# A change to a kernel

A Trainium2 kernel in raw Bass. Each change is traced through the code before it is run; then its result is given, and at the end why.

## The inputs

The reference program's inputs, by name, type and shape:

~~~text
x: float32 [3125, 128]
src: int32 [103125]
dst: int32 [103125]
edge_attr_32: float32 [103125, 32]
L0_gnn_W_msg: float32 [128, 128]
L0_gnn_b_msg: float32 [128]
L0_gnn_W_att: float32 [256, 1]
L0_gnn_b_att: float32 [1]
L0_gnn_W_ih: float32 [384, 128]
L0_gnn_b_ih: float32 [384]
L0_gnn_W_hh: float32 [384, 128]
L0_gnn_b_hh: float32 [384]
L0_gnn_gamma: float32 [128]
L0_gnn_beta: float32 [128]
L2_gnn_W_self: float32 [128, 128]
L2_gnn_b_self: float32 [128]
L2_gnn_W1: float32 [128, 128]
L2_gnn_gamma1: float32 [128]
L2_gnn_beta1: float32 [128]
L2_gnn_rm1: float32 [128]
L2_gnn_rv1: float32 [128]
L2_gnn_W2: float32 [128, 128]
L2_gnn_gamma2: float32 [128]
L2_gnn_beta2: float32 [128]
L2_gnn_rm2: float32 [128]
L2_gnn_rv2: float32 [128]
L3_gnn_W_l: float32 [128, 128]
L3_gnn_W_r: float32 [128, 128]
L3_gnn_W_e: float32 [32, 128]
L3_gnn_att: float32 [8, 16]
L3_gnn_bias: float32 [128]
L3_gnn_ln1_g: float32 [128]
L3_gnn_ln1_b: float32 [128]
L3_gnn_ln2_g: float32 [128]
L3_gnn_ln2_b: float32 [128]
L3_gnn_W1: float32 [128, 256]
L3_gnn_b1: float32 [256]
L3_gnn_W2: float32 [256, 128]
L3_gnn_b2: float32 [128]
~~~

## The kernel

This version passes the check below. Parts that the changes do not touch are left out, as marked.

~~~python
from contextlib import ExitStack
import concourse.bass as bass
from concourse import mybir
F32 = mybir.dt.float32
F16 = mybir.dt.float16
BF16 = mybir.dt.bfloat16
I32 = mybir.dt.int32
I16 = mybir.dt.int16
ALU = mybir.AluOpType
ACT = mybir.ActivationFunctionType
AX = mybir.AxisListType
ENGINE = mybir.EngineType
P = 128
D = 128
HEADS = 8
CH = D // HEADS
ROW = HEADS * (CH + 1)
# ... lines 18 to 29 left out
class Shapes:
    def __init__(self, n_nodes, n_edges):
        self.n = n_nodes
        self.nb = -(-n_nodes // P)
        self.last = n_nodes - (self.nb - 1) * P
# ... lines 35 to 38 left out
        assert self.tiles % 2 == 0
# ... lines 40 to 43 left out
        assert self.cut <= 512 and self.nc <= 16384 and self.nb * self.w <= SLOT
# ... lines 45 to 47 left out
        assert self.csteps <= 2048
        self.strides = -(-self.csteps // STRIDE)
        self.groups = -(-(self.pairs + self.nb - 1) // 2)
        self.padded = -(-self.groups // 16) * 16
    def rows(self, b):
        return P if b < self.nb - 1 else self.last
# ... lines 54 to 56 left out
    def up(self, step=1):
        self.n += step
        return self.sem, step
    def at(self, value):
        return self.base + value
class Net:
    def __init__(self, nc, ctx, s, io, out):
        self.nc, self.ctx, self.s, self.io, self.out = nc, ctx, s, io, out
        self.psum = ctx.enter_context(nc.psum_tensor("psum", [P, 8, 512], F32))
# ... lines 66 to 69 left out
    def sb(self, scope, name, shape, dt=F32, side="left"):
        self.names += 1
        return scope.enter_context(self.nc.sbuf_tensor(f"{name}_{self.names}", shape, dt, side=side))
    def dram(self, name, shape, dt=F32):
        return self.nc.dram_tensor(name, shape, dt, kind="Internal").ap()
    def flag(self, name, gathers=False):
        if self.free[gathers]:
            sem, base = self.free[gathers].pop()
        else:
            self.names += 1
            sem, base = self.ctx.enter_context(self.nc.semaphore(f"{name}_{self.names}")), 0
        self.held.append((gathers, Signal(sem, base)))
        return self.held[-1][1]
    def stage_over(self):
        for gathers, x in self.held:
            self.free[gathers].append((x.sem, x.base + x.n))
# ... lines 86 to 88 left out
    def values(self, engine, row, lo, hi, top):
        _, values = self.nc.values_load_multi_w_load_instructions(
            row[:, lo:hi], engines=[engine], min_val=0, max_val=top,
            skip_runtime_bounds_check_because="the tables are clamped to this range on the chip")
        return list(values)
class Registers:
    def __init__(self, k, engine, row, n, top, at_once=8):
        self.k, self.engine, self.row, self.n, self.top, self.at_once = k, engine, row, n, top, at_once
        self.ready = {}
        self.fill(0)
    def fill(self, i):
        if i < self.n:
            hi = min(self.n, i + self.at_once)
            self.ready.update(zip(range(i, hi), self.k.values(self.engine, self.row, i, hi, self.top)))
    def at(self, i):
        if i % self.at_once == 0:
            self.fill(i + self.at_once)
        return self.ready.pop(i)
    def take(self, i):
        self.fill(i + self.at_once)
        return [self.ready.pop(j) for j in range(i, min(i + self.at_once, self.n))]
class Path:
    def __init__(self, k, scope, name, last, every, src_table, dst_table, shift, windows, nsteps):
        self.k, self.last, self.every, self.src_table, self.dst_table = k, last, every, src_table, dst_table
        self.shift, self.windows = shift, windows
        self.tiles, self.width = last.shape[0] // every, src_table.shape[1]
# ... lines 115 to 129 left out
    def sync(self, e):
        io = self.k.io
        e.dma_start(self.win[:, :, :].rearrange("p t v -> p (t v)"), self.last.partition_broadcast(P)).then_inc(*self.loaded.up(16))
        e.dma_start(self.tile_no[:, :], io["c_tile_no"][0:self.tiles].partition_broadcast(P)).then_inc(*self.loaded.up(16))
# ... lines 134 to 158 left out
    def gpsimd(self, e):
        for c in range(self.nch):
            e.wait_ge(self.indexed.sem, self.indexed.at(c + 1))
            for to, table in ((self.src, self.src_table), (self.dst, self.dst_table)):
                e.indirect_dma_start(
                    to[:, c, :], None, table, bass.IndirectOffsetOnAxis(ap=self.index[:, c:c + 1], axis=0)).then_inc(*self.fetched.up(16))
class CountTables:
# ... lines 166 to 177 left out
    def stage(self, scope):
        k, s, n = self.k, self.k.s, self.k.s.csteps
        self.kb = -(-s.tiles // P)
        self.last = s.tiles - (self.kb - 1) * P
        self.cuts = [(lo, min(n, lo + 397)) for lo in range(0, n, 397)]
# ... lines 183 to 193 left out
        self.before = sb("before", [P, kb, n], F16)
# ... lines 195 to 198 left out
        self.fill, self.early = sb("c_fill", [1, s.strides], I32), sb("c_early", [1, s.strides])
# ... lines 200 to 208 left out
    def sync(self, e):
        io, kb, last, tiles = self.k.io, self.kb, self.last, self.k.s.tiles
        full = (kb - 1) * P
        e.dma_start(self.tile_no[:, :], io["c_tile_no"].partition_broadcast(P)).then_inc(*self.numbers_here.up(16))
        e.dma_start(self.step[:, :], io["c_step"]).then_inc(*self.numbers_here.up(16))
        e.wait_ge(self.blank.sem, self.blank.at(2))
        for rows, of, here in ((self.dst, io["dst_rows"], self.dst_here), (self.src, io["src_rows"], self.src_here)):
            for j in range(2):
                e.dma_start(rows[:, j, 0:kb - 1, :],
                                    of[j:j + full, :].rearrange("(b p) e -> p b e", p=P)).then_inc(*here.up(16))
                e.dma_start(rows[0:last, j, kb - 1, :], of[j + full:j + tiles, :]).then_inc(*here.up(16))
        e.dma_start(self.iota[:, :], io["c_iota"].partition_broadcast(P)).then_inc(*self.tables_here.up(16))
        e.dma_start(self.far[:, :], io["c_far"].partition_broadcast(P)).then_inc(*self.tables_here.up(16))
    def vector(self, e):
# ... lines 223 to 234 left out
        assert s.w == 5
# ... lines 236 to 256 left out
        for j, (what, op) in enumerate(((P - 1, ALU.bitwise_and), (7, ALU.logical_shift_right))):
# ... lines 258 to 269 left out
        for to, of in ((self.lows, self.iota), (self.keys, self.far)):
            e.tensor_copy(to[:, :, :], of[:, :].rearrange("p (n o) -> p n o", o=1)
                               .to_broadcast([P, of.shape[1], 2])).then_inc(*v.up())
        for c, (lo, hi) in enumerate(self.cuts):
# ... lines 274 to 289 left out
        e.wait_ge(self.emptied.sem, self.emptied.at(len(self.cuts)))
        self.places(e)
    def places(self, e):
        s, v = self.k.s, self.v
        assert STRIDE * PAIRS == 32 and SLOT == 128
# ... lines 295 to 298 left out
        e.tensor_scalar(self.fill[:, :], self.window[:, ::STRIDE], 3, None, ALU.logical_shift_right).then_inc(*v.up())
# ... lines 300 to 303 left out
        for to, more in ((self.clear, 1), (self.pair, PAIRS - 1)):
            e.tensor_scalar(to[:, :], self.fill[:, :], float(more), None, ALU.add).then_inc(*v.up())
        e.tensor_scalar(self.early[:, :], self.fill[:, :], 1.0, float(wide * (s.fills - 1)),
# ... lines 307 to 311 left out
        e.scalar_tensor_tensor(self.early[:, :], self.fill[:, :], float(wide), self.early[:, :],
# ... lines 313 to 319 left out
    def tensor(self, e):
# ... lines 321 to 323 left out
        for c, (lo, hi) in enumerate(self.cuts):
# ... lines 325 to 328 left out
            for q, parts in ((0, (0,)), (1, (1,)), (2, (2, 3)), (3, ())):
# ... lines 330 to 332 left out
                for i, (b, rows) in enumerate(terms):
                    deep = P if b < kb - 1 else self.last
                    last = e.matmul(bank[at + q][0:rows.shape[1], 0:few], rows[0:deep, :],
                                    self.before[0:deep, b, lo:hi], start=i == 0, stop=i == len(terms) - 1)
                last.then_inc(*self.summed.up())
        e.wait_ge(self.emptied.sem, self.emptied.at(len(self.cuts)))
        e.wait_ge(self.lows_kept.sem, self.lows_kept.at(len(self.cuts)))
    def scalar(self, e):
        for c, (lo, hi) in enumerate(self.cuts):
            e.wait_ge(self.summed.sem, self.summed.at(4 * c + 1))
            e.activation(self.low[:, lo:hi], self.k.bank[4 * (c % 2)][:, 0:hi - lo], ACT.Copy).then_inc(*self.lows_kept.up())
def tables(k, c):
# ... lines 345 to 349 left out
    with ExitStack() as scope:
# ... lines 351 to 353 left out
        groups = Path(k, scope, "e", io["dst_last"], 2, src_pairs, dst_pairs, 7, s.nb, 2 * s.padded)
        en = groups.nch
# ... lines 356 to 359 left out
        k.e_new = [k.dram(x, (s.padded, 2 * wide), BF16) for x in ("e_new_before", "e_new_behind")]
# ... lines 361 to 366 left out
        e_first = sb("first", [P, en])
# ... lines 368 to 375 left out
        rel_rows, *new_rows = (x.rearrange("g (k e) -> (g k) e", k=2) for x in (k.e_rel_rows, *k.e_new))
# ... lines 377 to 388 left out
        turns.append((rowf[:, :], pair[:, :, :].rearrange("p a c -> p (a c)")))
        early = len(turns)
        turns.append((rows3[:, :], trio[:, :, :].rearrange("p a c -> p (a c)")))
# ... lines 392 to 398 left out
        with k.nc.Block() as block:
            @block.vector
            def _(e):
                e.memset(k.eps[:, :], EPS).then_inc(*v.up())
                groups.vector(e, v)
                c.vector(e)
                e.memset(guard[:, :], -5.0).then_inc(*ends_ready.up())
                e.tensor_scalar(e_first[:, :], groups.window[:, :], float(P), None, ALU.mult).then_inc(*v.up())
                e.wait_ge(groups.fetched.sem, groups.fetched.at(32 * en))
                e.tensor_copy(e_dst[:, :, :], groups.dst[:, :, :]).then_inc(*v.up())
                t = v.n
                e.wait_ge(v.sem, v.at(t))
                e.tensor_copy(srcf[:, :, :], groups.src[:, :, :]).then_inc(*v.up())
# ... lines 412 to 414 left out
                e.tensor_copy(pair[:, 0, :], groups.tile[:, :]).then_inc(*v.up())
                e.tensor_copy(pair[:, 1, :], groups.window[:, :]).then_inc(*v.up())
# ... lines 417 to 421 left out
                for j, at in enumerate((0, wide - 1)):
                    e.scalar_tensor_tensor(ends[:, j, :], groups.window[:, :], 1024.0, key[:, :, at],
# ... lines 424 to 435 left out
                for j, at in enumerate((0, wide - 1)):
# ... lines 437 to 443 left out
            def _(e):
                c.tensor(e)
                e.wait_ge(ident_here.sem, ident_here.at(16))
                for i, (_, what) in enumerate(turns):
# ... lines 448 to 457 left out
            def _(e):
                c.gpsimd(e)
                groups.gpsimd(e)
# ... lines 461 to 464 left out
            def _(e):
                groups.sync(e)
# ... lines 467 to 492 left out
def count_matrix(k, c, counts, room):
# ... lines 494 to 498 left out
    with ExitStack() as scope:
# ... lines 500 to 507 left out
        with k.nc.Block() as block:
            @block.vector
            def _(e):
                e.memset(none[:, :], 0.0).then_inc(*consts.up())
                for q in range(chunks):
# ... lines 513 to 515 left out
                    for to, table, of in ((lows, c.lows, c.low), (keys, c.keys, c.key)):
                        wide_of = to.shape[3]
                        of_step = of[:, lo:lo + few].rearrange("p (n o i) -> p n o i", o=1, i=2)
                        every = table[:, :, :].rearrange("p (o v) i -> p o v i", o=1)
                        e.tensor_tensor(
                            to[:, q % ring, 0:few // 2, :, :], every.to_broadcast([P, few // 2, wide_of, 2]),
                            of_step.to_broadcast([P, few // 2, wide_of, 2]), ALU.is_equal).then_inc(*hots.up())
            @block.tensor
            def _(e):
# ... lines 525 to 529 left out
                for i in range(BANKS):
                    e.matmul(k.bank[i], none[:, 0:P], none[:, :], start=True, stop=True, skip_group_check=True)
                    last = clear(k.bank[i][:, 511:512])
                last.then_inc(*cleared.up())
                for j in range(s.strides):
# ... lines 535 to 540 left out
                    two = k.psum[:, bass.ds(2 * ahead, 2), :]
                    for i in range(2):
                        clear(two[:, i, 511:512])
                    if j % per == 0:
                        e.wait_ge(hots.sem, hots.at(2 * (j // per) + 2))
                    for i in range(j * STRIDE, min(s.csteps, (j + 1) * STRIDE)):
# ... lines 547 to 549 left out
                        last = e.matmul(flat[:, bass.ds(at, cols)], lows[hot], keys[hot], start=False, stop=True,
                                        skip_group_check=True)
                    last.then_inc(*counted.up())
            @block.scalar
            def _(e):
# ... lines 555 to 572 left out
                for fill in range(s.fills - 2, s.fills):
                    e.wait_ge(copied.sem, copied.at(copied.n))
                    pair = 2 * (fill % PAIRS)
                    few = min(STRIDE, s.windows - fill * STRIDE)
                    read_out(k.psum[:, pair:pair + 2, :],
                                       slice(fill * wide, fill * wide + few * w), few).then_inc(*copied.up())
# ... lines 579 to 614 left out
def load_nodes(k, e, to, loaded):
    s, full = k.s, (k.s.nb - 1) * P
    e.dma_start(to[:, 0:s.nb - 1, :], k.io["x"][0:full, :].rearrange("(b l) f -> l b f", l=P)).then_inc(*loaded.up(16))
    e.dma_start(to[0:s.last, s.nb - 1, :], k.io["x"][full:s.n, :]).then_inc(*loaded.up(16))
def layer0_sums(k, x_out, nodes, ht, counts):
# ... lines 620 to 624 left out
    with ExitStack() as scope:
# ... lines 626 to 638 left out
        with k.nc.Block() as block:
            @block.sync
            def _(e):
                e.wait_ge(padded.sem, padded.at(1))
                load_nodes(k, e, nodes, loaded)
                for to, what in ((w_msg[:, 0:D], io["L0_gnn_W_msg"]), (w_msg[:, D:D + 1], io["L0_gnn_W_att"][0:D, :]),
                                 (w_dst[:, :], io["L0_gnn_W_att"][D:2 * D, :]),
                                 (b_msg[:, :], io["L0_gnn_b_msg"].partition_broadcast(P)),
                                 (b_att[:, :], io["L0_gnn_b_att"].partition_broadcast(P))):
                    e.dma_start(to, what).then_inc(*loaded.up(16))
            @block.vector
            def _(e):
# ... lines 651 to 661 left out
                for n in range(s.nb * parts):
                    i, c = divmod(n, parts)
# ... lines 664 to 670 left out
            def _(e):
# ... lines 672 to 679 left out
                for n in range(s.nb * parts):
                    i, c = divmod(n, parts)
# ... lines 682 to 686 left out
            def _(e):
# ... lines 688 to 700 left out
                for c in range(8):
                    e.matmul(k.bank[c][:, 0:cut], w_dst[:, 0:1].to_broadcast([P, P]),
                                       ht[:, c * cut:(c + 1) * cut], start=True, stop=True).then_inc(*spread.up())
                e.wait_ge(kept.sem, kept.at(8))
                for n in range(s.nb * parts):
                    i, c = divmod(n, parts)
# ... lines 707 to 712 left out
def layer0_gates(k, x_out, nodes, ht):
    s, io, cut = k.s, k.io, k.s.cut
    agg = x_out[:, :, :].rearrange("p b f -> p (b f)")[:, 0:s.nc]
    new = nodes[:, :, :].rearrange("p b f -> p (b f)")
    with ExitStack() as scope:
# ... lines 718 to 727 left out
        with k.nc.Block() as block:
            @block.sync
            def _(e):
                for to, what in ((w_ih[:, :], io["L0_gnn_W_ih_t"]), (w_hh[:, :], io["L0_gnn_W_hh_t"]),
                                 (cols[:, 0:3], io["L0_gnn_b_ih_t"]), (cols[:, 3:6], io["L0_gnn_b_hh_t"]),
                                 (cols[:, 6:7], k.column("L0_gnn_gamma")), (cols[:, 7:8], k.column("L0_gnn_beta"))):
                    e.dma_start(to, what).then_inc(*loaded.up(16))
# ... lines 735 to 748 left out
            def _(e):
# ... lines 750 to 763 left out
                for c in range(8):
                    cs = slice(c * cut, (c + 1) * cut)
                    e.activation(new[:, cs], new[:, cs], ACT.Identity, bias=mv[:, 3:4], scale=mv[:, 2:3]).then_inc(*scaled.up())
            @block.vector
            def _(e):
                e.wait_ge(loaded.sem, loaded.at(16 * 6))
                e.tensor_tensor(bias[:, :], cols[:, 0:2], cols[:, 3:5], ALU.add).then_inc(*v.up())
                for c in range(8):
# ... lines 772 to 786 left out
                    e.tensor_tensor(new[:, cs], r, m, ALU.add).then_inc(*v.up())
# ... lines 788 to 790 left out
                    e.bn_stats(stats[:, c, :], new[:, c * cut:c * cut + real]).then_inc(*mixed.up())
# ... lines 792 to 862 left out
def hop(k, e, counts, halves, hopped, freed, first):
    s = k.s
    for b in range(s.nb):
        rows, q = s.rows(b), first + b
# ... lines 867 to 869 left out
        for i in range(s.nb):
            last = e.matmul(ps, counts[:, i, b * P:b * P + rows], halves[:, i, :], start=i == 0, stop=i == s.nb - 1)
        last.then_inc(*hopped.up())
def layer1(k, x, rdeg, counts):
    s = k.s
    share = -(-s.quads // s.nb)
    cuts = [(c, c * share, min((c + 1) * share, s.quads)) for c in range(s.nb) if c * share < s.quads]
    by_row = k.io["edge_t"].rearrange("i r e -> r i e")
    with ExitStack() as scope:
# ... lines 879 to 881 left out
        with ExitStack() as inner:
            rows = k.sb(inner, "hs", [P, s.nb, D])
            first = Halves(k, inner, x, halves[0], rows)
            v = k.flag("halves_vector")
            with k.nc.Block() as block:
# ... lines 887 to 890 left out
                def _(e):
                    first.scalar(e)
                @block.vector
                def _(e):
                    first.vector(e, v)
# ... lines 896 to 901 left out
        high, low, added = k.flag("high"), k.flag("low"), k.flag("added")
        part_here, part_summed = [k.flag("part_here") for _ in range(2)], k.flag("part_summed")
        with k.nc.Block() as block:
            @block.sync
            def _(e):
                for c, lo, hi in cuts:
# ... lines 908 to 917 left out
            def _(e):
                for n in range(3):
                    out = halves[(n + 1) % 2]
                    for b in range(s.nb):
# ... lines 922 to 925 left out
                        if q >= 4:
                            if n < 2 or b < 4:
                                e.wait_ge(low.sem, low.at(q - 3))
                            else:
                                e.wait_ge(added.sem, added.at(b - 3))
                        e.activation(tmp[0:r, q % 4, 0, :], k.bank[q % 8][0:r, D:2 * D], ACT.Copy,
                                              scale=rdeg[0:r, b:b + 1]).then_inc(*lower.up())
                        if n == 1 and b < len(cuts):
                            c, lo, hi = cuts[b]
# ... lines 935 to 941 left out
            def _(e):
                for n in range(3):
                    out = halves[(n + 1) % 2]
                    for b in range(s.nb):
# ... lines 946 to 961 left out
                        else:
                            e.tensor_tensor(x[0:r, b, :], x[0:r, b, :], t1, ALU.add).then_inc(*added.up())
                e.wait_ge(part_summed.sem, part_summed.at(len(cuts)))
                e.tensor_reduce(k.edge_sum[:, :], sums[:, 0:len(cuts)], AX.X, ALU.add).then_inc(*v.up())
        k.stage_over()
def layer2(k, x, rdeg, counts):
    s, io, cut = k.s, k.io, k.s.cut
    with ExitStack() as scope:
# ... lines 970 to 974 left out
        with ExitStack() as inner:
            halves = k.sb(inner, "halves", [P, s.nb, 2 * D + 1], F16)
            rows_of = mt[:, :].rearrange("p (b f) -> p b f", f=D)
            h = Halves(k, inner, x, halves, rows_of)
# ... lines 979 to 981 left out
            with k.nc.Block() as block:
                @block.sync
                def _(e):
                    for j, name in enumerate(names):
# ... lines 986 to 1017 left out
                def _(e):
                    for b in range(s.nb):
# ... lines 1020 to 1022 left out
                        e.transpose(k.bank[b % 8][:, 0:P], rows_of[:, b, :], k.ident[:, :]).then_inc(*turned.up())
# ... lines 1024 to 1031 left out
            with k.nc.Block() as block:
                @block.tensor
                def _(e):
                    for b in range(s.nb):
# ... lines 1036 to 1039 left out
                        for i in range(s.nb):
                            last = e.matmul(ps, counts[:, i, b * P:b * P + r], halves[:, i, :],
                                            start=i == 0, stop=i == s.nb - 1)
                        last.then_inc(*hopped.up())
# ... lines 1044 to 1076 left out
        with k.nc.Block() as block:
            @block.sync
            def _(e):
                for j, name in enumerate(("W1", "W2", "W_self")):
# ... lines 1081 to 1115 left out
def rows_of(row, blocks):
    return row[:, :].rearrange("p (o f) -> p o f", o=1).to_broadcast([P, blocks, row.shape[1]])
# ... lines 1118 to 1138 left out
def project(k, x, h, xr, own, w_e):
# ... lines 1140 to 1142 left out
    with ExitStack() as scope:
# ... lines 1144 to 1147 left out
        att, some, mean = sb("att_rows", [P, D]), sb("att_some", [P, 3, D]), sb("mean", [P, ROW])
# ... lines 1149 to 1156 left out
        with k.nc.Block() as block:
            @block.sync
            def _(e):
                for j in range(4):
                    e.dma_start(raw[j * DE:(j + 1) * DE, 2, :], io["L3_gnn_W_e"]).then_inc(*loaded.up(16))
                for to, what in ((att[:, :], io["att_row"].partition_broadcast(P)),
                                 (raw[:, 0, :], io["L3_gnn_W_l"]), (raw[:, 1, :], io["L3_gnn_W_r"]),
                                 (cols[:, 0:1], k.column("L3_gnn_ln1_g")), (cols[:, 1:2], k.column("L3_gnn_ln1_b"))):
                    e.dma_start(to, what).then_inc(*loaded.up(16))
                for lo in range(0, s.nb, part):
                    hi = min(lo + part, s.nb)
                    full = min(hi, s.nb - 1)
                    e.wait_ge(kept.sem, kept.at(2 * hi))
                    e.dma_start(k.xl[lo * P:full * P, :].rearrange("(b l) f -> l b f", l=P),
                                          xl[:, lo:full, :]).then_inc(*stored.up(16))
                    if hi == s.nb:
                        e.dma_start(k.xl[full * P:s.n, :], xl[0:s.last, full, :]).then_inc(*stored.up(16))
# ... lines 1174 to 1181 left out
            def _(e):
                e.wait_ge(widened.sem, widened.at(3))
                e.matmul(k.bank[7][:, 0:ROW], k.edge_sum[:, 0:1].to_broadcast([P, P]), flat[2],
# ... lines 1185 to 1194 left out
            def _(e):
# ... lines 1196 to 1199 left out
                e.scalar_tensor_tensor(some[:, :, :], raw[:, :, :], NEG_SLOPE, rows_of(att, 3), ALU.mult, ALU.mult).then_inc(*v.up())
                t = v.n
                e.wait_ge(v.sem, v.at(t))
                e.tensor_reduce(w[:, :, :, CH], some[:, :, :].rearrange("p j (h c) -> p j h c", c=CH),
# ... lines 1204 to 1215 left out
                for b in range(s.nb):
# ... lines 1217 to 1228 left out
                    e.tensor_tensor(zs, zs, rows_of(mean, few), ALU.add).then_inc(*v.up())
                    t = v.n
                    heads = zs.rearrange("p b (h c) -> p b h c", c=CH + 1)
                    e.wait_ge(v.sem, v.at(t))
                    e.scalar_tensor_tensor(heads[:, :, :, 0:CH], heads[:, :, :, 0:CH], 0.0,
                                                    att_of(k, few), ALU.max, ALU.mult).then_inc(*v.up())
                    t = v.n
                    e.wait_ge(v.sem, v.at(t))
                    e.tensor_reduce(own[:, lo:b + 1, :], heads, AX.X, ALU.add).then_inc(*v.up())
        k.stage_over()
def att_of(k, rows):
    return k.att[:, :, 0:CH].rearrange("p (o h) c -> p o h c", o=1).to_broadcast([P, rows, HEADS, CH])
class Batch:
    def __init__(self, i, first, n):
# ... lines 1243 to 1276 stand in the diff
        return 2 * (u + 1) + sum(b.first <= u for b in plan)
    def new_rows(b):
        return 16 * 2 * sum(a.n for a in plan if a.two == b.two and a.i <= b.i)
    with ExitStack() as scope:
        def sb(name, shape, dt=F32):
            return k.sb(scope, name, shape, dt)
        src, regs = sb("src", [P, 4 * s.padded], I32), sb("regs", [1, 2, steps], I32)
        place, iota = sb("place", [P, 16]), sb("iota", [P, P])
        rel, minus_rel = sb("rel", [P, 4 * s.padded]), sb("minus_rel", [P, 4 * s.padded])
        rows, edges = sb("rows", [P, ring, 4 * ROW]), sb("edges", [P, slots, P])
        rel_row, hot = sb("rel_row", [P, slots, 4 * P], I16), sb("hot", [P, 2, 4 * P])
        z, alpha = sb("z", [P, 2, 4 * ROW]), sb("alpha", [P, 2, 4, 16, HEADS])
        new, trial, last = sb("new", [P, 2, 2, 4 * P], BF16), sb("trial", [P, 2, 4 * P]), sb("last", [P, 4 * P])
# ... lines 1290 to 1298 left out
        apart = sb("apart", [P, 2, 4, P])
        rows2 = sb("rows2", [P, 2, D])
        v, s_own = k.flag("attention_vector"), k.flag("attention_scalar")
        loaded, ready, own_here = k.flag("attention_loaded"), k.flag("attention_ready"), k.flag("own_rows_here")
        got = [k.flag("rows_got", True) for _ in range(slots)]
        edge_here, rel_here = ([k.flag(q) for _ in range(slots)] for q in ("edges_here", "rel_here"))
        new_here = [k.flag("new_here") for _ in range(2)]
        hots, products, sums, leaky, alphas = (k.flag(q) for q in ("hots", "logit_products", "sums", "leaky", "alphas"))
        turned, trials, lines_here, lines_kept, chained = (k.flag(q) for q in (
            "alpha_turned", "trials", "lines_here", "lines_kept", "chained"))
        carries_here, carried, tops, less, exps = (k.flag(q) for q in (
            "carries_here", "carried", "tops", "alpha_less", "alpha_exp"))
# ... lines 1311 to 1317 stand in the diff
        def pair_of(g):
            return k.psum[:, 2 * (g % 2):2 * (g % 2) + 2, 0:2 * ROW]
        def rows_at(g):
            return rows[:, g % ring, :]
        def weight_of(u, lo, hi):
            b = batch_of(u)
            return weight[:, b.two, :, u - b.first, lo:hi]
        with k.nc.Block() as block:
            @block.sync
            def _(e):
                for to, what in ((src[:, :], k.e_src), (place[:, :], io["c_step"]), (rel[:, :], k.e_rel),
                                 (regs[:, :, :], k.e_regs[:, 0:steps].rearrange("(o a) n -> o a n", o=1)),
                                 (iota[:, :], io["c_iota"].partition_broadcast(P)),
                                 (by_pair[:, :, :, :], k.e_rows[0:2, 0:steps].rearrange("(o a) (n v) -> o a n v", o=1, v=2)),
                                 (firsts[:, :, :].rearrange("p n v -> p (n v)"), k.e_rows[2, 0:steps].partition_broadcast(HEADS)),
                                 (rows2[:, 0, :], io["L3_gnn_bias"].partition_broadcast(P)),
                                 (rows2[:, 1, :], io["L3_gnn_b2"].partition_broadcast(P))):
                    e.dma_start(to, what).then_inc(*loaded.up(16))
                e.wait_ge(loaded.sem, loaded.at(here))
                pair = Registers(k, ENGINE.SP, regs[0:1, 0, :], 2 * groups, s.pairs)
                pairs_t = io["edge_t"].rearrange("q (v r) e -> (q v) r e", v=2)
                def fetch(g):
                    r, old = g % slots, g - slots
                    two = pair.at(2 * g), pair.at(2 * g + 1)
                    if old >= 0:
                        e.wait_ge(products.sem, products.at(old + 1))
                    for j, at in enumerate(two):
                        e.dma_start(edges[j * P // 2:(j + 1) * P // 2, r, :], pairs_t[bass.ds(at, 1), :, :]
                                                    .rearrange("o r e -> (o r) e")).then_inc(*edge_here[r].up(16))
                    if old >= 0:
# ... lines 1348 to 1362 stand in the diff
                e.dma_start(xr[0:s.last, s.nb - 1, :], k.xl[full:s.n, :]).then_inc(*own_here.up(16))
                e.wait_ge(own_here.sem, own_here.at(32))
            @block.gpsimd
            def _(e):
                e.wait_ge(loaded.sem, loaded.at(here))
                for g in range(groups):
                    r = g % slots
                    if g >= slots:
                        e.wait_ge(sums.sem, sums.at(g - slots + 1))
                    if g >= ring:
                        e.wait_ge(weighted.sem, weighted.at(g - ring + 1))
                    for j in range(4):
                        at = 4 * g + j
# ... lines 1376 to 1383 stand in the diff
                    r, two, pair = g % slots, g % 2, pair_of(g)
                    node_rows = [xr[:, bass.ds(block_of.at(2 * g + j), 1), :].rearrange("p o f -> p (o f)") for j in range(2)]
                    e.wait_ge(hots.sem, hots.at(g + 1))
                    e.wait_ge(edge_here[r].sem, edge_here[r].at(2 * lap(g)))
                    if g >= 2:
                        e.wait_ge(sums.sem, sums.at(g - 1))
                    for j in range(4):
                        if j % 2 == 0:
                            e.matmul(pair[:, j // 2, :], edges[:, r, :], w_e[:, j:j + 2, :].rearrange("p j f -> p (j f)"),
                                     start=True, stop=False)
                        final = e.matmul(pair[:, j // 2, j % 2 * ROW:(j % 2 + 1) * ROW], hot[:, two, j * P:(j + 1) * P],
                                         node_rows[j // 2], start=False, stop=j % 2 == 1)
                    final.then_inc(*products.up())
                def turn_alpha(b):
                    e.wait_ge(alphas.sem, alphas.at(b.over))
                    if b.i:
                        e.wait_ge(weights.sem, weights.at(2 * b.i))
                    for j in range(4):
                        e.transpose(turn_bank[0:b.lines, j * P:(j + 1) * P], alpha[:, b.two, j, 0:b.n, :]
                                              .rearrange("p c h -> p (c h)"), k.ident[:, :]).then_inc(*turned.up())
                def turn_ends(b):
                    for j, at in enumerate((4 * P - 1, 0)):
# ... lines 1406 to 1413 left out
                def turn_weights(b):
# ... lines 1415 to 1419 left out
                    for j in range(4):
                        e.transpose(misc[:, j * P:j * P + b.lines], last[0:b.lines, j * P:(j + 1) * P],
                                            k.ident[0:b.lines, 0:b.lines]).then_inc(*back.up())
                def sum_rows(u):
                    at, bank = u % deep, k.bank[6 + u % 2]
                    if u >= 2:
                        e.wait_ge(added.sem, added.at(adds(u - 2)))
                    if u in begun:
                        i = begun[u].i
                        e.wait_ge(spread.sem, spread.at(3 * i + 3))
                        e.matmul(bank[:, 2 * wide:2 * wide + scaled], is_first[:, :], factor[:, :], start=True, stop=False)
                        e.matmul(bank[:, 2 * wide:2 * wide + scaled], others[:, :], ones[:, :],
                                            start=False, stop=True).then_inc(*factors.up())
                    e.wait_ge(hot_scalar.sem, hot_scalar.at(u + 1))
                    if vector_hots(u):
                        e.wait_ge(hot_vector.sem, hot_vector.at(vector_hots(u)))
                    e.wait_ge(filled.sem, filled.at(u + 1))
                    e.wait_ge(weighted.sem, weighted.at(u + 1))
                    for j in range(4):
                        to = bank[:, j // 2 * wide:(j // 2 + 1) * wide]
                        final = e.matmul(to, near_hot[:, at, j, :], both[:, at, j, :], start=j % 2 == 0, stop=j % 2 == 1)
                    final.then_inc(*totals.up())
# ... lines 1442 to 1456 stand in the diff
                    if b.i:
                        e.wait_ge(chained.sem, chained.at(4 * b.i))
                    for j in range(2):
                        to, mark = line[:, j, :, 1:b.n + 1], fresh[:, j, :, 1:b.n + 1]
                        if j:
                            to, mark = to[:, :, ::-1], mark[:, :, ::-1]
                        e.activation(mark, begins[:, j:j + 1, b.first:b.over].to_broadcast([1, HEADS, b.n]),
                                                   ACT.Copy).then_inc(*lines_kept.up())
                        e.wait_ge(lines_here.sem, lines_here.at(2 * b.i + 2))
                        e.activation(to, misc[0:1, j * P:j * P + b.lines]
                                                   .rearrange("p (c h) -> p h c", h=HEADS), ACT.Copy).then_inc(*lines_kept.up())
                def exponentials(b):
# ... lines 1469 to 1471 left out
                    e.activation(fall[:, b.two, 2:3], fall[:, b.two, 1:2], ACT.Exp).then_inc(*exps.up())
                def keep_weights(b):
                    if b.i >= 2:
                        e.wait_ge(weighted.sem, weighted.at(plan[b.i - 2].over))
                        e.wait_ge(filled.sem, filled.at(plan[b.i - 2].over))
                    for j, bank in enumerate((turn_bank, misc)):
                        e.wait_ge(back.sem, back.at(8 * b.i + 4 * j + 4))
                        e.activation(
                            weight[:, b.two, :, 0:b.n, j * HEADS:(j + 1) * HEADS],
                            bank[:, :].rearrange("p (k c h) -> p k c h", k=4, h=HEADS)[:, :, 0:b.n, :], ACT.Copy).then_inc(*weights.up())
                def fill(u):
                    at, mine = u % deep, scalar_hots(u)
                    if u >= deep:
                        e.wait_ge(totals.sem, totals.at(u - deep + 1))
                    e.wait_ge(weights.sem, weights.at(2 * batch_of(u).i + 2))
                    e.activation(both[:, at, :, D:], weight_of(u, 0, 2 * HEADS), ACT.Copy).then_inc(*filled.up())
                    if u >= 2:
                        e.wait_ge(hot_scalar.sem, hot_scalar.at(u - 1))
                    for j in range(mine):
                        e.activation(apart[:, u % 2, j, :], iota[:, :], ACT.Abs,
                                            bias=minus_rel[:, 4 * u + j:4 * u + j + 1]).then_inc(*far.up())
                    e.wait_ge(far.sem, far.at(far.n))
                    e.activation(near_hot[:, at, 0:mine, :], apart[:, u % 2, 0:mine, :], ACT.Relu,
# ... lines 1495 to 1509 stand in the diff
            @block.vector
            def _(e):
                e.memset(acc[:, :, :], 0.0).then_inc(*v.up())
                e.memset(ones[:, :], 1.0).then_inc(*v.up())
                e.memset(line[:, :, :, 0], NONE).then_inc(*v.up())
                e.memset(fresh[:, :, :, 0], NONE).then_inc(*v.up())
                e.wait_ge(loaded.sem, loaded.at(here))
                e.tensor_reduce(begins[:, :, :], by_pair[:, :, :, :], AX.X, ALU.min).then_inc(*v.up())
                t = v.n
                e.wait_ge(v.sem, v.at(t))
                e.tensor_scalar(minus_rel[:, :], rel[:, :], -1.0, None, ALU.mult).then_inc(*ready.up())
                heads = k.ident[0:HEADS, 0:HEADS]
                e.tensor_copy(mask[:, 0:D].rearrange("p (h c) -> p h c", c=CH),
                                   heads.rearrange("p (h o) -> p h o", o=1).to_broadcast([HEADS, HEADS, CH])).then_inc(*v.up())
                e.tensor_copy(mask[:, D:], heads).then_inc(*v.up())
                e.wait_ge(v.sem, v.at(v.n))
                block_of = Registers(k, ENGINE.DVE, regs[0:1, 1, :], 2 * groups, s.nb - 1)
                def one_hots(g):
                    e.wait_ge(rel_here[g % slots].sem, rel_here[g % slots].at(lap(g)))
                    if g >= 2:
                        e.wait_ge(products.sem, products.at(g - 1))
                    e.tensor_scalar(hot[:, g % 2, :], rel_row[:, g % slots, :], place[:, 0:1], None, ALU.is_equal).then_inc(*hots.up())
                def add_rows(g):
                    e.wait_ge(products.sem, products.at(g + 1))
                    e.wait_ge(got[g % slots].sem, got[g % slots].at(4 * lap(g)))
# ... lines 1535 to 1542 left out
                def head_sums(g):
# ... lines 1544 to 1547 left out
                    e.tensor_reduce(alpha[:, b.two, :, g - b.first, :], z[:, g % 2, :].rearrange(
                        "p (v h c) -> p v h c", v=4, h=HEADS), AX.X, ALU.add).then_inc(*alphas.up())
                def scan(b, j, initial):
                    to, at, what = trial[0:b.lines, j, :], new[0:b.lines, b.two, j, :], turn_bank[0:b.lines, :]
                    if j:
                        to, at, what = to[:, ::-1], at[:, ::-1], what[:, ::-1]
                    return e.tensor_tensor_scan(to, at, what, initial, ALU.add, ALU.max)
                def scan_alone(b):
                    e.wait_ge(turned.sem, turned.at(4 * b.i + 4))
                    e.wait_ge(new_here[b.two].sem, new_here[b.two].at(new_rows(b)))
# ... lines 1558 to 1582 left out
                def below_top(b):
# ... lines 1584 to 1588 left out
                    e.tensor_tensor(fall[:, b.two, 0:1], carry[0:HEADS, 0:1], trial[0:HEADS, 0, 0:1], ALU.subtract).then_inc(*v.up())
                    t = v.n
                    e.scalar_tensor_tensor(last[0:b.lines, :], new[0:b.lines, b.two, 1, :], 0.0, top,
                                                   ALU.is_lt, ALU.mult).then_inc(*less.up())
                    e.wait_ge(v.sem, v.at(t))
                    e.scalar_tensor_tensor(fall[:, b.two, 1:2], new[0:HEADS, b.two, 0, 0:1], 0.0,
                                                   fall[:, b.two, 0:1], ALU.is_equal, ALU.mult).then_inc(*less.up())
                def spread_fall(b):
                    if b.i:
                        e.wait_ge(factors.sem, factors.at(b.i))
                    node = firsts[:, b.first, 0:1]
                    e.tensor_scalar(is_first[:, :], iota[0:HEADS, :], node, None, ALU.is_equal).then_inc(*spread.up())
                    e.tensor_scalar(others[:, :], iota[0:1, :], node[0:1, :], None, ALU.not_equal).then_inc(*spread.up())
                    e.wait_ge(exps.sem, exps.at(2 * b.i + 2))
                    e.tensor_scalar(factor[:, :], mask[:, :], fall[:, b.two, 2:3], None, ALU.mult).then_inc(*spread.up())
                def weigh(u):
                    at, b = u % deep, batch_of(u)
                    if u >= deep:
                        e.wait_ge(totals.sem, totals.at(u - deep + 1))
# ... lines 1608 to 1611 left out
                    e.tensor_tensor(
                        both[:, at, :, 0:D].rearrange("p v (h c) -> p v h c", c=CH),
                        rows_at(u).rearrange("p (v h c) -> p v h c", v=4, h=HEADS)[:, :, :, 0:CH],
                        weight_of(u, 0, HEADS).rearrange("p v (h o) -> p v h o", o=1).to_broadcast([P, 4, HEADS, CH]),
                        ALU.mult).then_inc(*weighted.up())
                def add(u):
                    bank = k.bank[6 + u % 2]
                    blocks = [acc[:, bass.ds(block_of.at(2 * u + j), 1), :].rearrange("p o f -> p (o f)") for j in range(2)]
                    e.wait_ge(totals.sem, totals.at(u + 1))
                    if u in begun:
                        to = blocks[0][:, 0:scaled]
                        if u:
                            e.wait_ge(added.sem, added.at(adds(u - 1)))
                        e.wait_ge(factors.sem, factors.at(begun[u].i + 1))
                        e.tensor_tensor(to, to, bank[:, 2 * wide:2 * wide + scaled], ALU.mult).then_inc(*added.up())
# ... lines 1627 to 1650 stand in the diff
                            part(b)
        k.stage_over()
def feed_forward(k, x, h, acc, xr, own):
    s, io = k.s, k.io
    wide = 400
    assert wide * 8 == s.nb * P
    full = (s.nb - 1) * P
    with ExitStack() as scope:
        def sb(name, shape, dt=F32):
            return k.sb(scope, name, shape, dt)
        w1, w2, cols = sb("w1", [P, 2 * D]), sb("w2f", [P, 2, D]), sb("cols4", [P, 4])
        den, mid = sb("den", [P, s.nb, HEADS]), sb("mid4", [P, 2, s.nb * P])
# ... lines 1663 to 1670 left out
        def per_head(m):
            return m.rearrange("p b (h o) -> p b h o", o=1).to_broadcast([P, s.nb, HEADS, CH])
# ... lines 1673 to 1675 left out
        with k.nc.Block() as block:
            @block.sync
            def _(e):
                for to, what in ((w1[:, :], io["L3_gnn_W1"]),
# ... lines 1680 to 1682 left out
                    e.dma_start(to, what).then_inc(*loaded.up(16))
                e.wait_ge(done.sem, done.at(s.nb))
                e.dma_start(k.out[0:full, :].rearrange("(b l) f -> l b f", l=P), x[:, 0:s.nb - 1, :]).then_inc(*output.up(16))
                e.dma_start(k.out[full:s.n, :], x[0:s.last, s.nb - 1, :]).then_inc(*output.up(16))
# ... lines 1687 to 1734 left out
            def _(e):
# ... lines 1736 to 1739 left out
                for i in range(16):
                    c, j = divmod(i, 2)
# ... lines 1742 to 1745 left out
            def _(e):
                affine.tensor(e)
                e.wait_ge(loaded.sem, loaded.at(16 * 5))
                for i in range(16):
                    c, j = divmod(i, 2)
# ... lines 1751 to 1791 left out
def layouts(inputs):
# ... lines 1793 to 1798 left out
    dst = np.concatenate([dst, np.full(room, s.pad_dst, dst.dtype)])
# ... lines 1800 to 1819 left out
def kernel(**inputs):
# ... lines 1821 to 1825 left out
    io = {name: nc.dram_tensor(name, a.shape, mybir.dt.from_np(a.dtype), kind="ExternalInput").ap()
# ... lines 1827 to 1831 left out
~~~

## The check

Each version is built for the chip and then run in the instruction-level simulator with its race detector on. The run must end, and the outputs must be finite and agree with the reference within bounds. A version can fail by a data race, a semaphore race, a deadlock, NaN or inf, wrong values, a read of memory that it has not written, or a refusal by the build. The simulator fills memory that was never written with NaN and refuses most reads of bytes that still belong to an earlier tile.

## Change 1, to the kernel above

~~~diff
--- before.py
+++ after.py
@@ -1243,34 +1243,47 @@
         self.i, self.first, self.n = i, first, n
         self.over, self.two, self.lines = first + n, i % 2, n * HEADS
 def batches(groups):
-    full, rest = divmod(groups, 16)
-    sizes = [16] * full
-    if rest:
-        last = (16 + rest) // 3
-        sizes = sizes[:-1] + [16 + rest - last, last]
-        if sizes[-2] > 16:
-            sizes[-2:] = [16, rest]
+    full = (groups - 16) // 16
+    rest = groups - 16 * full - 12
+    assert 6 <= rest <= 16
+    sizes = [16] * full + [rest, 6, 6]
     found, first = [], 0
     for i, n in enumerate(sizes):
         found.append(Batch(i, first, n))
         first += n
     return found
+def schedule(plan, groups, lag, late):
+    slots, u = [], 0
+    while u < groups:
+        t, due = len(slots), []
+        while u < groups and len(due) < (2 if t >= late else 1) and t >= lag:
+            if next(b for b in plan if b.first <= u < b.over).over + 6 > t:
+                break
+            due.append(u)
+            u += 1
+        slots.append(due)
+    return slots
 def attention(k, x, h, xr, w_e, acc):
     s, io, groups = k.s, k.io, k.s.groups
     steps = 2 * s.padded
     ring, slots, ahead, deep, lag = 28, 6, 4, 4, 22
     wide = D + 2 * HEADS
     scaled = D + HEADS
+    cuts = s.nb // 5
+    assert s.nb % 5 == 0
     here = 16 * 9
     full = (s.nb - 1) * P
     plan = batches(groups)
+    due = schedule(plan, groups, lag, groups - 32)
+    due.append([])
+    slot_of = {u: t for t, some in enumerate(due) for u in some}
     begun = {b.first: b for b in plan}
     def batch_at(t, piece):
         return next((b for b in plan if b.over + piece == t), None)
     def batch_of(g):
         return next(b for b in plan if b.first <= g < b.over)
     def scalar_hots(u):
-        return 4 if u < groups - lag - 2 else 2
+        return 4 if slot_of[u] < groups - 2 else 2
     def vector_hots(u):
         return sum(4 - scalar_hots(i) for i in range(u + 1))
     def adds(u):
@@ -1311,7 +1324,7 @@
         back, weights = k.flag("turned_back"), k.flag("weights")
         spread, factors, filled, weighted = (k.flag(q) for q in ("spread", "factors", "filled", "weighted"))
         far, hot_scalar, hot_vector = k.flag("apart"), k.flag("hot_by_scalar"), k.flag("hot_by_vector")
-        totals, added, biased = k.flag("totals"), k.flag("added"), k.flag("biased")
+        totals, added = k.flag("totals"), k.flag("added")
         turn_bank, misc = k.bank[4], k.bank[5]
         def lap(g):
             return 16 * (g // slots + 1)
@@ -1348,15 +1361,15 @@
                         e.wait_ge(hots.sem, hots.at(old + 1))
                     e.dma_start(rel_row[:, r, :], k.e_rel_rows[g, :].partition_broadcast(P)).then_inc(*rel_here[r].up(16))
                 for g in range(groups):
-                    if g in begun:
-                        b = begun[g]
+                    b = batch_at(g, -1)
+                    if b:
                         if b.i >= 2:
                             e.wait_ge(less.sem, less.at(3 * (b.i - 1)))
                         for j in range(2):
                             for c in range(b.n):
                                 at = slice(HEADS * c, HEADS * (c + 1))
                                 e.dma_start(
-                                    new[at, b.two, j, :], k.e_new[j][g + c, :].partition_broadcast(HEADS)).then_inc(*new_here[b.two].up(16))
+                                    new[at, b.two, j, :], k.e_new[j][b.first + c, :].partition_broadcast(HEADS)).then_inc(*new_here[b.two].up(16))
                     fetch(g)
                 e.wait_ge(products.sem, products.at(groups))
                 e.dma_start(xr[:, 0:s.nb - 1, :], k.xl[0:full, :].rearrange("(b l) f -> l b f", l=P)).then_inc(*own_here.up(16))
@@ -1376,8 +1389,6 @@
                         e.indirect_dma_start(
                             rows[:, g % ring, j * ROW:(j + 1) * ROW], None, k.xl,
                             bass.IndirectOffsetOnAxis(ap=src[:, at:at + 1], axis=0)).then_inc(*got[r].up(16))
-                e.tensor_tensor(h[:, :, :], h[:, :, :], rows2[:, 0:1, :].to_broadcast([P, s.nb, D]), ALU.add).then_inc(*biased.up())
-                e.tensor_tensor(x[:, :, :], x[:, :, :], rows2[:, 1:2, :].to_broadcast([P, s.nb, D]), ALU.add).then_inc(*biased.up())
             @block.tensor
             def _(e):
                 def logits(g):
@@ -1442,15 +1453,15 @@
                 e.wait_ge(loaded.sem, loaded.at(here))
                 block_of = Registers(k, ENGINE.PE, regs[0:1, 1, :], 2 * groups, s.nb - 1)
                 logits(0)
-                for t in range(groups + lag):
+                for t in range(len(due)):
                     if t + 1 < groups:
                         logits(t + 1)
                     for piece, turn in ((0, turn_alpha), (1, turn_ends), (2, turn_carries), (5, turn_weights)):
                         b = batch_at(t, piece)
                         if b:
                             turn(b)
-                    if t >= lag:
-                        sum_rows(t - lag)
+                    for u in due[t]:
+                        sum_rows(u)
             @block.scalar
             def _(e):
                 def keep_ends(b):
@@ -1495,15 +1506,15 @@
                                                bias=1.0, scale=-1.0).then_inc(*hot_scalar.up())
                 e.wait_ge(loaded.sem, loaded.at(here))
                 e.wait_ge(ready.sem, ready.at(1))
-                for t in range(groups + lag):
+                for t in range(len(due)):
                     b = batch_at(t, 1)
                     if b:
                         keep_ends(b)
                     b = batch_at(t, 5)
                     if b:
                         keep_weights(b)
-                    if 0 <= t + 1 - lag < groups:
-                        fill(t + 1 - lag)
+                    for u in (due[t + 1] if t + 1 < len(due) else []):
+                        fill(u)
                     b = batch_at(t, 4)
                     if b:
                         exponentials(b)
@@ -1627,24 +1638,29 @@
                     for j, to in enumerate(blocks):
                         e.wait_ge(added.sem, added.at(adds(u) - 2 + j))
                         e.tensor_tensor(to, to, bank[:, j * wide:(j + 1) * wide], ALU.add).then_inc(*added.up())
+                def add_bias(i):
+                    c, second = divmod(i, 2)
+                    to = (x if second else h)[:, 5 * c:5 * c + 5, :]
+                    e.tensor_tensor(to, to, rows_of(rows2[:, second, :], 5), ALU.add).then_inc(*v.up())
                 one_hots(0)
                 one_hots(1)
-                for t in range(groups + lag + 1):
-                    u = t - lag
+                for t in range(len(due)):
                     if t + 2 < groups:
                         one_hots(t + 2)
                     if t < groups:
                         add_rows(t)
-                    if u in begun:
-                        spread_fall(begun[u])
-                    if 0 <= u < groups:
+                    for u in due[t]:
+                        if u in begun:
+                            spread_fall(begun[u])
                         weigh(u)
                     if t < groups:
                         bend(t)
-                    if u >= 1:
-                        add(u - 1)
+                    for u in due[t - 1] if t else []:
+                        add(u)
                     if t < groups:
                         head_sums(t)
+                    if t < 2 * cuts:
+                        add_bias(t)
                     for piece, part in ((0, scan_alone), (2, scan_ends), (3, scan_all), (4, below_top)):
                         b = batch_at(t, piece)
                         if b:
~~~

### Trace

1. Hunks in order.
 - `batches`: sizes become `[16] * full + [rest, 6, 6]`, with `assert 6 <= rest <= 16`.
 - `schedule`: lists, per trip, the groups to sum; up to two per trip from `late`.
 - `attention` head: `cuts`, `due`, `slot_of`; `scalar_hots` goes by slot.
 - Flags: `biased` goes.
 - sync: the `new` rows are loaded at `batch_at(g, -1)` instead of at the batch's first group.
 - gpsimd: the two bias additions on `h` and `x` go.
 - tensor, scalar, vector: loops over `len(due)`; `sum_rows`, `fill`, `weigh`, `add` iterate over `due`.
 - vector: `add_bias(t)` for t < `2 * cuts`.

2. Shapes. `assert wide * 8 == s.nb * P` with `wide = 400` gives nb = 25, so `s.nb % 5 == 0` holds and `cuts = 5`. `add_bias` runs for i = 0..9: c = 0..4, blocks 5c..5c+4, once on `h` and once on `x`, covering 25 blocks each. `rows_of(rows2[:, second, :], 5)` broadcasts [128,128] to [128,5,128], matching the slice. Everything is SBUF fp32 starting at partition 0, legal for VectorE, and the Trainium skill's quadrant hazard for two SBUF inputs does not apply.

3. Does VectorE see `rows2`? It waits `loaded.at(here)` with here = 144; the sync list has nine entries, the last two being `rows2`. Each slice of `h` and `x` is touched once, and no other printed line of the block touches them. `biased` has no printed wait. The extra `v.up()` falls between other uses, but they take `t = v.n` when emitted on the same engine, so their targets include it. Closed.

4. Batch sizes. Let G = `groups`. With q = (G-16) mod 16, rest = q + 4; the assert needs q in 2..12. The lines that give `pairs` are left out, so G cannot be formed and the assert remains the one unseen quantity. Sizes sum to 16*full + rest + 12 = G. Lines per batch are 48 to 128, multiples of 8, which fit 128 partitions and the 16-wide `alpha`, `weight` and `line` use.

5. Simulate `schedule`. Below `late` = G-32, u = t-22: a 16-batch's first u is allowed at over+6 = first+22, so one per trip without a gap. At t = G-32 the next u is G-54. With rest = 16, F = G-28 ends the last full batch. Groups F-26..F-17 take t = F-4..F; the last full batch opens at F+6 = G-22 and ends at G-15; the rest batch takes G-6..G+1; the first six-batch takes G+2..G+4; the last takes G+6..G+8. With rest = 6, F = G-18: groups up to F-33 by t = F-13; F-32..F-17 at F-10..F-3; F-16..F-1 at G-12..G-5; rest at G-4..G-2; then G..G+2; then G+6..G+8. After the appended empty trip the loops run to G+9, beyond the last piece (5) at G+5. The final `add` is reached through `due[t - 1]`.

6. Can ScalarE wait on itself in `keep_weights`? It waits `filled.at(plan[b.i - 2].over)` at trip over+5, and `fill` runs one trip before the slot. The condition is slot(over of i-2, minus 1) <= over_i + 5. Steady state: over_(i-2)+21 against +37. Last batch: slots G+1 (rest 16) and G-2 (rest 6) against G+5. Second last: G-15 and G-5 against G-1. At one per trip a 6+6 tail would miss by four trips; the doubled rate closes it. `weighted.at` of the same group is met by VectorE no later than trip G+1, which does not need this batch's weights.

7. Does the row ring stall? gpsimd's fetch of g waits `weighted.at(g - 27)`, i.e. group g-28, while VectorE's `add_rows(g)` waits that fetch before any `weigh` of trip g. So slot(u) <= u+27 is needed. A batch's first group opens at first+n+6 <= first+22, and within a batch backlog only shrinks: with rest = 16, G-28 goes at G-6, exactly 22. Closed.

8. Two groups in one trip, slots {u-2,u-1} at t-1 and {u,u+1} at t. PE `sum_rows(u)` waits `adds(u - 2)`, done on VectorE in trip t by `add(u-2)`. Before that VectorE does `one_hots(t+2)` (needs products of group t, PE trip t-1), `weigh(u)` (totals of u-4) and `weigh(u+1)` (totals of u-3), all earlier PE trips. `sum_rows(u+1)` needs `add(u-1)`, also trip t, which needs totals from PE trip t-1. No cycle. Banks 6 and 7 alternate, and the `added` wait precedes rewriting. The `adds(u)` arithmetic follows group order, which is kept.

9. `fill` for due[t+1] = {u,u+1} at scalar trip t: `totals.at(u + 1 - deep + 1)` needs group u-3, and due[t] holds at most u-2 and u-1, so group u-3 was summed by PE trip t-1. `weights.at(2i+2)` is met since `keep_weights` runs before `fill` in trip over+5, and slot >= over+6 gives fill trip >= over+5.

10. `spread_fall` inside the due loop: its `factors.at(b.i)` needs the previous batch's first `sum_rows`; with at least six groups per batch at two per trip it is at least three trips earlier. A slot that holds the end of one batch and the start of the next runs weigh, spread_fall, weigh, and PE's `spread.at(3*i+3)` follows. `fall` for batch b is read before `below_top` of b+2: rest batch at G-6 or G-4 against G+4. The scalar write into `fall` column 2 is in `exponentials`, whose waits are partly left out.

11. Sync prefetch. At g = over-1 it waits `less.at(3*(b.i-1))`, met by `below_top(i-2)` at trip over_(i-2)+4, which needs fetched groups up to over_(i-2)+6. The wait stands before fetch of at least over_(i-2)+11, so no cycle. `b.first + c` picks the right row. The last batch loads at g = G-1, inside the range. `new_rows(b)` still counts 32*n per batch of the parity. The next load on that flag follows `less` of the same parity, after `scan_alone` waited, so increments are not mixed.

12. Overlap of batch pipelines: pieces 0..5 finish at over+5, the next batch starts at over+6 or later. `turn_alpha` waits `weights.at(2 * b.i)`, covering both `turn_bank` and `misc`. `alpha` reuse two batches on comes after `scan_alone(i)` waited on `turned`, on the same VectorE.

13. `scalar_hots` switches once, monotone in u, and `slot_of` has every group. `vector_hots` sums the complement; the vector's writing lines are left out but belong to `weigh`, still called in order. `Registers.at` is likewise consumed in order by `add`.

14. Weighing. The riskiest point is the ScalarE self-wait on `filled` for the last six-group batch, closed by slot G+1 <= G+5. No printed line yields a race or a cycle. What remains is the unseen G against `assert 6 <= rest <= 16`, and hidden waits in `weigh` and `exponentials`. The forecast is a pass.

Verdict before the run: it passes the check (chance of passing: 80 in 100).

### Result

The version passed the check. It also gave the right result on a Trainium2 chip.

## Why change 1 passed

A near version deadlocked:

~~~text
DeadlockException: Deadlock detected!
simulate(): machine quiescent with 7 timeline(s) still parked — deadlock:
  Core 0: DVE waits for SP, SP waits for DVE.
  Core 0: DVE is stuck at I-51176 (EventSemaphore, just before kernel.py:1545): c_blank_75 (Sem114) is 783 and must be >= 799. SP I-30675 (DMACopy, kernel.py:1365) would add 16, but comes 12 instructions after I-30655, where SP is stuck.
  Core 0: SP is stuck at I-30655 (DMACopy, kernel.py:1374): alpha_less_203 (Sem138) is 36 and must be >= 39. DVE I-51190 (TensorTensor, kernel.py:1602) would add 1, but comes 8 instructions after I-51176, where DVE is stuck; 13 more instructions would add to it.
[cut]
~~~

From that version to this one:

~~~diff
--- before.py
+++ after.py
@@ -1244,11 +1244,8 @@
         self.over, self.two, self.lines = first + n, i % 2, n * HEADS
 def batches(groups):
-    full = max(0, groups - 16) // 16
-    rest = groups - 16 * full
-    sizes = [16] * full
-    while rest:
-        n = min(16, rest if rest <= 4 else max(4, (rest + 1) // 2))
-        sizes.append(n)
-        rest -= n
+    full = (groups - 16) // 16
+    rest = groups - 16 * full - 12
+    assert 6 <= rest <= 16
+    sizes = [16] * full + [rest, 6, 6]
     found, first = [], 0
     for i, n in enumerate(sizes):
@@ -1365,6 +1362,6 @@
                     e.dma_start(rel_row[:, r, :], k.e_rel_rows[g, :].partition_broadcast(P)).then_inc(*rel_here[r].up(16))
                 for g in range(groups):
-                    if g in begun:
-                        b = begun[g]
+                    b = batch_at(g, -1)
+                    if b:
                         if b.i >= 2:
                             e.wait_ge(less.sem, less.at(3 * (b.i - 1)))
@@ -1373,5 +1370,5 @@
                                 at = slice(HEADS * c, HEADS * (c + 1))
                                 e.dma_start(
-                                    new[at, b.two, j, :], k.e_new[j][g + c, :].partition_broadcast(HEADS)).then_inc(*new_here[b.two].up(16))
+                                    new[at, b.two, j, :], k.e_new[j][b.first + c, :].partition_broadcast(HEADS)).then_inc(*new_here[b.two].up(16))
                     fetch(g)
                 e.wait_ge(products.sem, products.at(groups))
~~~

The easiest place to break is the wait on `less` that SP makes before it refills `new`. It needs `below_top` of batch i-2, which DVE runs in trip over_(i-2)+4. That trip starts with `one_hots(t + 2)`, so `rel_row` of group over_(i-2)+6 must already be on its way, and SP issues it in program order in `fetch(g)`.

The near version waited at `if g in begun`, at group over_(i-2)+n_(i-1). SP had then fetched only to over_(i-2)+n_(i-1)-1, so a batch i-1 of 6 or fewer groups stops it before the fetch that DVE needs. The halving rule allows such a batch: for a remainder of 16 to 31 groups it makes the second tail batch 4 to 8 groups. The message shows the cycle: SP has `less` at 36 and needs 39, so i = 14 and batch 12 is unfinished, while DVE lacks the 16 of a later SP DMA at kernel.py:1365, which the diff header places at the `rel_row` load.

Now `b = batch_at(g, -1)` puts the wait at over_i-1, and `sizes = [16] * full + [rest, 6, 6]` keeps two successive batches at 12 groups or more. SP has then fetched at least to over_(i-2)+10, against a need of +6. Sizes of 6 with the old wait point would stop at +5, one short. The kernel before the change was protected by its larger second-to-last batch, at least 12 groups. The rule comes from the code; the message confirms the cycle.

The trace in hindsight. The forecast was right. Step 11 decided it: the need of over_(i-2)+6 against a wait "before fetch of at least over_(i-2)+11" is exactly the margin that the near version lacked. Recounted, the tables of steps 5 and 6 hold, including slot G+1 against G+5 for the `filled` wait. Step 14 ranks the `filled` wait as riskiest, while the near run failed at the wait of step 11. Step 4 left G open; the passing build settles that `assert 6 <= rest <= 16` holds. Step 10 left waits in `exponentials` unseen, and step 13 relied on the unprinted writes in `weigh`; the simulator pass found no fault there.

To carry over. When batch sizes or a prefetch point change in a software pipeline, compare the last group that the in-order loader has fetched before its reuse wait with the furthest group that the consumer needs, lookahead included, to release that wait. Do it for the smallest neighbouring batches.
